# A change to a kernel

A Trainium2 kernel in raw Bass. Each change is traced through the code before it is run; then its result is given, and at the end why.

## The inputs

From the reference program:

~~~python
kernel_name = 'mk_perceiver_d4_seqx_r4_76f787'
~~~

The reference program's inputs, by name, type and shape:

~~~text
x: float32 [1, 128, 256]
ctx_1024: float32 [1, 12544, 256]
mask_BxS2_bf1: bool [1, 12544]
L0_xattn_Wq: float32 [256, 256]
L0_xattn_bq: float32 [256]
L0_xattn_Wk: float32 [256, 256]
L0_xattn_bk: float32 [256]
L0_xattn_Wv: float32 [256, 256]
L0_xattn_bv: float32 [256]
L0_xattn_Wo: float32 [256, 256]
L0_xattn_bo: float32 [256]
L0_attn_W_q: float32 [256, 256]
L0_attn_W_dkv: float32 [256, 64]
L0_attn_W_uk: float32 [64, 256]
L0_attn_W_uv: float32 [64, 256]
L0_attn_W_o: float32 [256, 256]
L0_attn_ln_gamma: float32 [64]
L0_attn_ln_beta: float32 [64]
L0_ffn_w_gate: float32 [768, 256]
L0_ffn_w_up: float32 [768, 256]
L0_ffn_w_down: float32 [256, 768]
L1_xattn_Wq: float32 [256, 256]
L1_xattn_bq: float32 [256]
L1_xattn_Wk: float32 [256, 256]
L1_xattn_bk: float32 [256]
L1_xattn_Wv: float32 [256, 256]
L1_xattn_bv: float32 [256]
L1_xattn_Wo: float32 [256, 256]
L1_xattn_bo: float32 [256]
L1_attn_w_qkv: float32 [256, 3072]
L1_attn_w_out: float32 [1024, 256]
L1_attn_b_out: float32 [256]
L1_attn_ln_gamma: float32 [256]
L1_attn_ln_beta: float32 [256]
L1_ffn_W1: float32 [8, 256, 1024]
L1_ffn_b1: float32 [8, 1024]
L1_ffn_W2: float32 [8, 1024, 256]
L1_ffn_b2: float32 [8, 256]
L1_ffn_Wr: float32 [256, 8]
L1_ffn_br: float32 [8]
L2_xattn_projection: float32 [64, 256]
L2_attn_Wqkv: float32 [16, 256, 48]
L2_attn_bqkv: float32 [16, 48]
L2_attn_Wout: float32 [256, 256]
L2_attn_bout: float32 [256]
L2_ffn_weight: float32 [256, 256]
L2_ffn_bias: float32 [256]
L3_xattn_Wq: float32 [256, 256]
L3_xattn_bq: float32 [256]
L3_xattn_Wk: float32 [256, 256]
L3_xattn_bk: float32 [256]
L3_xattn_Wv: float32 [256, 256]
L3_xattn_bv: float32 [256]
L3_xattn_Wo: float32 [256, 256]
L3_xattn_bo: float32 [256]
L3_xattn_theta: float32 [16]
L3_xattn_gate: float32 [256]
L3_attn_Wq: float32 [256, 256]
L3_attn_bq: float32 [256]
L3_attn_Wk: float32 [256, 256]
L3_attn_bk: float32 [256]
L3_attn_Wv: float32 [256, 256]
L3_attn_bv: float32 [256]
L3_attn_Wo: float32 [256, 256]
L3_attn_bo: float32 [256]
L3_ffn_Wg: float32 [4, 256]
L3_ffn_bg: float32 [4]
L3_ffn_Wi: float32 [1024, 256]
L3_ffn_Wo: float32 [256, 1024]
L3_ffn_A: float32 [4, 4, 256]
L3_ffn_B: float32 [4, 1024, 4]
~~~

## The kernel

This version passes the check below. Parts that the changes do not touch are left out, as marked.

~~~python
from contextlib import ExitStack
import numpy as np
import concourse.bass as bass
from concourse import mybir
ALU = mybir.AluOpType
ACT = mybir.ActivationFunctionType
F32 = mybir.dt.float32
F32R = mybir.dt.float32r
BF16 = mybir.dt.bfloat16
U8 = mybir.dt.uint8
U32 = mybir.dt.uint32
AX_X = mybir.AxisListType.X
P = 128
S = 128
# ... lines 15 to 21 left out
BANK = 512
# ... lines 23 to 63 left out
def constants():
    p = np.arange(P)
    half = DH // 2
    inv_freq = (np.float32(1.0) / np.float32(10000.0) ** (np.arange(half, dtype=np.float32) / np.float32(half)))
    angle = np.arange(S, dtype=np.float32)[None, :] * inv_freq.astype(np.float32)[(p % DH) % half][:, None]
    sign = np.where(p % DH < half, -1.0, 1.0)[:, None]
    high = 390656.0 * 256
    fill = np.where(p == 0, high, np.where(p == 1, 1e8 - high, 0.0))[:, None] * np.ones((1, P))
    made = {
        "identity": np.eye(P), "ones": np.ones((P, P)), "fill": fill,
        "causal": np.where(p[None, :] > p[:, None], NEG, 0.0), "causal_T": np.where(p[:, None] > p[None, :], NEG, 0.0),
        "rope_cos": np.cos(angle), "rope_sin": np.sin(angle) * sign,
        "head16": p[:, None] // 16 == np.arange(8)[None, :], "head32": p[:, None] // 32 == np.arange(4)[None, :],
        "neg_half": np.full((P, 1), -0.5),
        "turned": (p % DH < 2)[:, None],
        "turn_sign": np.where(p % DH == 0, -1.0, np.where(p % DH == 1, 1.0, 0.0))[:, None],
    }
    return np.concatenate([np.asarray(made[n], np.float32) for n, _ in CONSTS], axis=1)
class Order:
    def __init__(self, eng, sem):
        self.eng, self.sem, self.n = eng, sem, 0
    def after(self, ins):
        self.n += 1
        ins.then_inc(self.sem, 1)
        self.eng.wait_ge(self.sem, self.n)
class Layer:
    def __init__(self, net, name):
        self.net, self.nc, self.name = net, net.nc, name
        self.sems = {}
        self.ctx = ExitStack()
    def __getitem__(self, name):
        if name not in self.sems:
            self.sems[name] = self.nc.alloc_semaphore(f"{self.name}_{name}")
        return self.sems[name]
    def sb(self, name, shape, dt=F32):
# ... lines 99 to 104 stand in the diff
    def __exit__(self, *exc):
        self.ctx.close()
        if exc[0] is None:
            self.nc.clear_and_free_semaphores(list(self.sems.values()))
            self.nc.all_engine_barrier()
class Net:
    def __init__(self, nc, ctx, ins):
        self.nc, self.ins = nc, ins
        self.const_at, n = columns(CONSTS)
        self.const_sb = ctx.enter_context(nc.sbuf_tensor("consts", [P, n], F32))
        self.ident_bf = ctx.enter_context(nc.sbuf_tensor("ident_bf", [P, P], BF16))
        self.causal_bf = ctx.enter_context(nc.sbuf_tensor("causal_bf", [P, 4, P], BF16))
        self.causal_T_bf = ctx.enter_context(nc.sbuf_tensor("causal_T_bf", [P, 4, P], BF16))
        self.zeros_bf = ctx.enter_context(nc.sbuf_tensor("zeros_bf", [P, BANK], BF16))
        self.spread = ctx.enter_context(nc.sbuf_tensor("spread", [2 * H, H, 32], F32R))
        self.x = ctx.enter_context(nc.sbuf_tensor("x_rows", [S, D], F32))
        self.kv = ctx.enter_context(nc.sbuf_tensor("feature_sums", [64, D + 1], F32))
        self.turn = ctx.enter_context(nc.sbuf_tensor("turn", [P, 24], F32))
        self.arena = ctx.enter_context(nc.sbuf_tensor("weights", [P, ARENA], F32))
        self.loaded = [nc.alloc_semaphore(f"{n}_weights_loaded") for n in LAYERS]
        self.first_loaded = nc.alloc_semaphore("x_and_consts_loaded")
        self.second_part_loaded = nc.alloc_semaphore("L0_xattn_second_part_loaded")
    def const(self, name):
        a, b = self.const_at[name]
        return self.const_sb[:, a:b]
    def w(self, layer, name, **split):
        at = weights_at(layer)
        a, b = columns(PACKS[layer])[0][name]
        v = self.arena[:, at + a:at + b]
        return v.rearrange("p (c n) -> p c n", **split) if split else v
    def load_weights(self, eng, k):
        if k < len(LAYERS) and LAYERS[k] not in IN_PARTS:
            n, at = columns(PACKS[LAYERS[k]])[1], weights_at(LAYERS[k])
            eng.dma_start(self.arena[:, at:at + n], self.ins[f"pack_{LAYERS[k]}"]).then_inc(self.loaded[k], 16)
# ... lines 139 to 150 left out
    def __init__(self, L, bank=7):
        self.L, self.net, self.bank = L, L.net, bank
# ... lines 153 to 161 left out
        L, x = self.L, self.net.x
# ... lines 163 to 166 left out
        L = self.L
# ... lines 168 to 171 left out
        L = self.L
# ... lines 173 to 178 left out
        L = self.L
# ... lines 180 to 185 left out
        L = self.L
# ... lines 187 to 191 left out
        self.L, self.tag, self.src, self.C, self.dst, self.bank = L, tag, src, C, dst, bank
    def tensor(self, pe, ready, n=1):
        L, C = self.L, self.C
# ... lines 195 to 200 left out
        L, C = self.L, self.C
# ... lines 202 to 214 left out
def project_T(pe, out, xT, W, cols):
    C = W.shape[1]
    for c in range(C):
        last = pe.matmul(out, W[:, c, cols], xT[:, c, :], start=c == 0, stop=c == C - 1, skip_group_check=True)
# ... lines 219 to 223 left out
class SelfAttention:
# ... lines 225 to 227 left out
        self.L, self.dh, self.scale, self.causal, self.units = L, dh, scale, causal, units
# ... lines 229 to 238 left out
    def spread_vector(self, dve, u, qT):
        L, per = self.L, P // self.dh
        if u >= 2:
            dve.wait_ge(L["scores_ready"], u - 1)
        mask = L.net.const("head16" if self.dh == 16 else "head32")
        for b in range(self.blocks):
            last = dve.tensor_tensor(self.q_heads[:, u % 2, b * per:(b + 1) * per, :],
                                     times(qT[:, u * self.blocks + b, :], per), wide(mask, S), ALU.mult)
        last.then_inc(L["q_heads_ready"], 1)
    def scores(self, pe, u):
        L, per, bank = self.L, P // self.dh, u % 2 * 2
        pe.wait_ge(L["q_heads_ready"], u + 1)
        if u >= 2:
            pe.wait_ge(L[self.BANK_FREED], u - 1)
        for g in range(2):
            if self.causal:
                pe.matmul(L.ps[:, bank + g, :], L.net.ident_bf[:, :],
                          L.net.causal_bf[:, :, :].rearrange("p a b -> p (a b)"), start=True, stop=False,
                          skip_group_check=True)
            for h in range(4 * g, 4 * g + 4):
                last = pe.matmul(L.ps[:, bank + g, h % 4 * S:(h % 4 + 1) * S], self.q_heads[:, u % 2, h, :],
                                 self.kT[:, u * self.blocks + h // per, :], start=h % 4 == 0 and not self.causal,
                                 stop=h % 4 == 3, skip_group_check=True)
        last.then_inc(L["scores_ready"], 1)
    def output(self, pe, u):
        L, dh = self.L, self.dh
        pe.wait_ge(L["pT_ready_act"], u + 1)
        pe.wait_ge(L["pT_ready_dve"], u + 1)
        for h in range(self.HEADS):
            at = (u * self.HEADS + h) * dh
            last = pe.matmul(L.ps[:, u % 2 * 2, h * dh:(h + 1) * dh], self.pT[:, u % 2, h, :], self.v[:, at:at + dh],
                             start=h == 0, stop=h == self.HEADS - 1, skip_group_check=True)
        last.then_inc(L["out_in_psum"], 1)
    def tensor(self, pe, meanwhile=None):
# ... lines 273 to 278 stand in the diff
                pe.wait_ge(L["pT_ready_act"], u - 1)
                pe.wait_ge(L["pT_ready_dve"], u - 1)
            for h in range(self.HEADS):
# ... lines 282 to 294 stand in the diff
            if u < self.units:
                act.wait_ge(L["centred"], u + 1)
                p = self.p[:, u % 2, :, :]
                act.activation(p, p, ACT.Exp, scale=self.scale).then_inc(L["p_ready"], 1)
            if u:
                v, b = u - 1, 4 + (u - 1) % 2 * 2
                act.wait_ge(L["pT_in_psum"], v + 1)
                if v >= 2:
                    act.wait_ge(L["out_in_psum"], v - 1)
                act.activation(self.pT[:, v % 2, 0:4, :], L.ps[:, b, :].rearrange("p (h n) -> p h n", h=4),
                               ACT.Copy).then_inc(L["pT_ready_act"], 1)
    def divide(self, dve, u):
        L, dh, width = self.L, self.dh, self.HEADS * self.dh
        dve.wait_ge(L["out_in_psum"], u + 1)
        dve.tensor_tensor(self.out[:, u * width:(u + 1) * width].rearrange("p (h n) -> p h n", n=dh),
                          L.ps[:, u % 2 * 2, 0:width].rearrange("p (h n) -> p h n", n=dh),
                          wide(self.den[:, u % 2, 1, :], dh), ALU.mult).then_inc(L["attended"], 1)
    def vector(self, dve, qT):
        L, o = self.L, self.L.order(dve, "attention_dve")
        for u in range(self.units + 1):
            if u < self.units:
                dve.wait_ge(L["scores_ready"], u + 1)
                o.after(dve.tensor_reduce(self.mx[:, u % 2, :], self.scores_psum(u), AX_X, ALU.max))
                if u >= 2:
                    dve.wait_ge(L["pT_in_psum"], u - 1)
                dve.tensor_tensor(self.p[:, u % 2, :, :], self.scores_psum(u), wide(self.mx[:, u % 2, :], S),
                                  ALU.subtract).then_inc(L["centred"], 1)
                if u + 2 < self.units:
                    self.spread_vector(dve, u + 2, qT)
            if u:
                v, b = u - 1, 5 + (u - 1) % 2 * 2
                den = self.den[:, v % 2, :, :]
                dve.wait_ge(L["p_ready"], v + 1)
                o.after(dve.tensor_reduce(den[:, 0, :], self.p[:, v % 2, :, :], AX_X, ALU.add))
# ... lines 329 to 335 left out
class TransposedSelfAttention(SelfAttention):
    BANK_FREED = "centred"
    def output(self, pe, u):
        L, dh = self.L, self.dh
        pe.wait_ge(L["pT_ready"], u + 1)
        for h in range(self.HEADS):
            at, q = (u * self.HEADS + h) * dh, h % 4 * dh
            last = pe.matmul(L.ps[q:q + dh, 4, h // 4 * S:(h // 4 + 1) * S], self.v[:, at:at + dh],
                             self.pT[:, u % 2, h, :], start=True, stop=True, skip_group_check=True)
        last.then_inc(L["out_in_psum"], 1)
    def tensor(self, pe, features):
        L = self.L
# ... lines 348 to 367 left out
        L = self.L
# ... lines 369 to 387 left out
        L, o = self.L, self.L.order(dve, "attention_dve")
# ... lines 389 to 422 left out
    at, bank, before, used = {}, [], [], {}
# ... lines 424 to 441 left out
class CrossAttention:
    PIECES = 9
    PIECE_OPS = 7
    def __init__(self, L, causal=False, masked=False, turned=False, dequantizing=False):
        self.L, self.net, self.nc, self.dequantizing = L, L.net, L.nc, dequantizing
# ... lines 447 to 493 left out
        L = self.L
# ... lines 495 to 498 left out
    def pack_keys(self, sp, m, quarter):
        L, s = self.L, m % 3
# ... lines 501 to 506 left out
        sp.dma_start(self.k_packed[s][0:32, quarter, :, :].rearrange("p d t -> p (d t)").bitcast(F32),
                     self.k_ring[own, m % K_RING, 0, :, :].rearrange("p d t -> p (d t)").bitcast(F32))\
          .then_inc(L[f"packed{s}_{quarter}"], 16)
        sp.dma_start(self.k_packed[s][32:96, quarter, :, :].rearrange("p d t -> p (d t)").bitcast(F32),
                     self.k_ring[own, m % K_RING, :, :, :].rearrange("p a d t -> p a (d t)").bitcast(F32))\
          .then_inc(L[f"packed{s}_{quarter}"], 16)
    def load_key_mask(self, act, m):
        L, s = self.L, m % 3
# ... lines 515 to 518 left out
        L, s = self.L, n % 2
# ... lines 520 to 525 left out
        L = self.L
# ... lines 527 to 530 left out
        L, tail = self.L, slice(96, P)
# ... lines 532 to 540 left out
        L = self.L
# ... lines 542 to 553 left out
        L = self.L
# ... lines 555 to 561 left out
        L = self.L
# ... lines 563 to 573 left out
        L, ins = self.L, self.net.ins
# ... lines 575 to 610 left out
        L, xnT = self.L, self.norm.xnT
# ... lines 612 to 619 left out
    def pe_project(self, pe, n, part):
        if n >= NCHUNK:
            return
        L, x, (wk, wv) = self.L, self.ctx_halves[n % 3], self.w_halves
# ... lines 624 to 637 left out
        for a, b, e in terms:
            start, stop = (a, b, e) == terms[0], (a, b, e) == terms[-1]
            if part < 2:
                d = part
                last = pe.matmul(L.ps[:, KV_BANK, d * KEYS:(d + 1) * KEYS], wk[:, b, e, d * P:(d + 1) * P],
                                 x[:, a, e, :], start=start, stop=stop, skip_group_check=True)
            else:
                t = part - 2
                last = pe.matmul(L.ps[:, self.v_bank(n), t * D:(t + 1) * D], x[:, a, e, t * P:(t + 1) * P], wv[:, b, e, :],
                                 start=start, stop=stop, skip_group_check=True)
        if part % 2:
            last.then_inc(L["k_in_psum" if part == 1 else "v_in_psum"], 1)
    def pe_batch(self, pe, step, d):
# ... lines 651 to 653 left out
        L, batch, slot, bank = self.L, 2 * n + d, n % K_RING, self.L.ps[:, M_BANK:M_BANK + 4, :]
# ... lines 655 to 660 left out
        for strips in ((0, 1), (2, 3)) if step < LAG else ((0, 1, 2, 3),):
            if batch:
                pe.wait_ge(L["batch_reduced"], 2 * (batch - 1) + strips[-1] // 2 + 1)
            if self.masked:
                for r in strips:
                    own = slice(32 * r, 32 * r + 2)
                    pe.matmul(bank[:, r, :], self.fill_terms[own, :], times(self.fill_rows[n % 2][own, :], 2), start=True,
                              stop=False, tile_position=(32 * r, 0), skip_group_check=True)
            for k in range(2):
                for r in strips:
                    own = slice(32 * r, 32 * r + 32)
                    last = pe.matmul(bank[:, r, k * KEYS:(k + 1) * KEYS], self.q_hi[own, 8 * d + 2 * r + k, :],
                                     self.k_ring[own, slot, 0, d, :], start=not self.masked, stop=not cornered,
                                     tile_position=(32 * r, 0), skip_group_check=True)
                    if k and r % 2 and not cornered:
                        last.then_inc(L["batch_scored"], 1)
        if cornered:
            for r in range(4):
                for k in range(2):
                    last = pe.matmul(bank[:, r, (k + 1) * KEYS - P:(k + 1) * KEYS], self.net.ident_bf[:, :],
                                     self.net.causal_bf[:, 0, :], start=False, stop=True, skip_group_check=True)
# ... lines 682 to 684 left out
        L, bank = self.L, E_BANK[unit]
# ... lines 686 to 689 left out
        elif bank in E_BANKS:
# ... lines 691 to 693 left out
    def pe_unit(self, pe, m, u):
        if not 0 <= m < NCHUNK:
            return
        L, s, half, quarter = self.L, m % 3, u // 4, u % 4
        unit = E_AT["scores", m, u]
        bank = E_BANK[unit]
# ... lines 700 to 704 left out
        if half == 0:
            pe.wait_ge(L[f"packed{s}_{quarter}"], 32 * (m // 3 + 1))
# ... lines 707 to 710 left out
        if cornered:
            pe.matmul(L.ps[:, bank, :], self.net.ident_bf[:, :],
                      self.net.causal_T_bf[:, :, :].rearrange("p a b -> p (a b)"), start=True, stop=False,
                      skip_group_check=True)
        for d in range(DC):
            pair = quarter + 4 * d
            last = pe.matmul(L.ps[:, bank, d * 2 * S:(d + 1) * 2 * S],
                             self.k_packed[s][:, quarter, d, half * P:(half + 1) * P],
                             q[:, 2 * pair:2 * pair + 2, :].rearrange("p h n -> p (h n)"), start=not cornered,
                             stop=True, skip_group_check=True)
        last.then_inc(L["e_filled"], 1)
    def pe_turned(self, pe, b):
        L, unit = self.L, E_AT["turned", b]
# ... lines 724 to 727 left out
    def pe_factor(self, pe, b):
        L, unit = self.L, E_AT["factor", b]
        pe.wait_ge(L["e_drained"], E_AT["turned", b] + 1)
        self.pe_bank_free(pe, unit)
        for i in range(4):
            last = pe.matmul(L.ps[:, E_BANK[unit], i * S:(i + 1) * S],
                             self.net.spread[:, 4 * i:4 * i + 4, :].rearrange("p h n -> p (h n)"),
                             self.stage_T[0:2 * H, :], start=True, stop=True, skip_group_check=True)
        last.then_inc(L["e_filled"], 1)
    def pe_attend(self, pe, m, half):
        if not 0 <= m < NCHUNK:
            return
        L, t = self.L, 2 * m + half
# ... lines 741 to 743 left out
        for h in range(H):
            q, col = h % 4 * 32, h // 4 * S
            at = h % 8 // 2 * 4 + h // 8 * 2 + h % 2
            last = pe.matmul(L.ps[q:q + DH + 1, ACC_BANK, col:col + S], self.v_ring[:, m % V_RING, half, h, :],
                             self.p[t % P_RING][:, at, :], start=False, stop=True, skip_group_check=True)
        last.then_inc(L["tile_attended"], 1)
    def tensor(self, pe):
        L = self.L
# ... lines 752 to 755 left out
        pe.matmul(L.ps[:, ACC_BANK, :], self.net.zeros_bf[:, 0:P], self.net.zeros_bf[:, :], start=True, stop=True,
                  skip_group_check=True)
# ... lines 758 to 834 left out
        L, t, quarter = self.L, 2 * m + u // 4, u % 4
# ... lines 836 to 845 left out
        L = self.L
# ... lines 847 to 856 left out
        L = self.L
# ... lines 858 to 864 left out
        L, unit = self.L, E_AT["turned", b]
# ... lines 866 to 870 left out
        L, unit = self.L, E_AT["factor", b]
# ... lines 872 to 879 left out
        L, net = self.L, self.net
# ... lines 881 to 888 left out
        L = self.L
# ... lines 890 to 897 left out
        L, c = self.L, n % 3
# ... lines 899 to 904 left out
        L = self.L
# ... lines 906 to 911 left out
        L = self.L
# ... lines 913 to 915 left out
        L = self.L
# ... lines 917 to 958 left out
    def gpsimd(self, pool):
        L, ones = self.L, self.net.const("ones")
# ... lines 961 to 975 left out
        def split_keys(n):
# ... lines 977 to 982 left out
            if old >= 0:
                for quarter in range(4):
                    pool.wait_ge(L[f"packed{old % 3}_{quarter}"], 32 * (old // 3 + 1))
# ... lines 986 to 1008 left out
        L = self.L
# ... lines 1010 to 1028 left out
        L, tn = self.L, self.net.turn
# ... lines 1030 to 1041 left out
        L, batch = self.L, 2 * n + d
# ... lines 1043 to 1048 left out
        L, stage, first = self.L, self.stage, b % 2
# ... lines 1050 to 1068 left out
        L, acc = self.L, self.L.ps[:, ACC_BANK, :]
# ... lines 1070 to 1075 left out
        L = self.L
# ... lines 1077 to 1089 left out
        L, net = self.L, self.net
# ... lines 1091 to 1159 left out
        self.L, self.net = L, L.net
    def tensor(self, pe, n, banks):
        name, row_blocks = self.SHAPES[n]
        w = self.net.w(QUANTIZED, name, c=row_blocks)
        for k in range(12):
            r, c = k % row_blocks, k // row_blocks
            last = pe.transpose(self.L.ps[:, banks[k // 4], k % 4 * P:(k % 4 + 1) * P], w[:, r, c * P:(c + 1) * P],
                                self.net.const("identity"))
        last.then_inc(self.L["w_in_psum"], 1)
    def scalar(self, act, n, banks):
        w = self.net.w(QUANTIZED, self.SHAPES[n][0])
        act.wait_ge(self.L["w_in_psum"], n + 1)
        for k in range(3):
            last = act.activation(w[:, k * BANK:(k + 1) * BANK], self.L.ps[:, banks[k], :], ACT.Copy)
        last.then_inc(self.L["w_turned"], 1)
class LatentAttention:
    RANK = 64
    TURNED_IN = ((4, 5, 6), (0, 3, 7), (1, 3, 4))
    def __init__(self, L):
        self.L, self.net, self.norm = L, L.net, NormRows(L)
        sb = L.sb
        self.turned = TurnedWeights(L)
        self.qT, self.kT = sb("qT", [P, DC, S]), sb("kT", [P, DC, S])
        self.turned_part = sb("turned_part", [P, DC, S])
        self.lat = sb("lat", [S, self.RANK])
        self.latT = sb("latT", [self.RANK, S])
        self.lat_stats = sb("lat_stats", [S, 12])
        self.v, self.o = sb("v", [S, D]), sb("o", [S, D])
        self.oT = sb("oT", [P, DC, S])
        self.att = SelfAttention(L, DH, DH ** -0.5, True, 2, self.kT, self.v, self.o)
        self.attended = Transposed(L, "oT", self.o, DC, self.oT, 5)
    def w(self, name, **split):
        return self.net.w(self.L.name, name, **split)
    def sync(self, sp):
        self.net.load_weights(sp, LAYERS.index(self.L.name) + 1)
    def tensor(self, pe):
# ... lines 1196 to 1201 stand in the diff
        for bank, name in ((1, "W_q"), (2, "W_q_swapped")):
            for c in range(DC):
                last = project_T(pe, L.ps[:, bank, c * S:(c + 1) * S], xnT, self.w(name, c=DC),
                                 slice(c * P, (c + 1) * P))
            last.then_inc(L["q_in_psum"], 1)
        pe.wait_ge(L["lat_ready"], 1)
        pe.transpose(L.ps[0:n, 3, 0:S], self.lat[:, :], self.net.const("identity")).then_inc(L["latT_in_psum"], 1)
        pe.wait_ge(L["latT_ready"], 1)
        pe.wait_ge(L["w_turned"], 1)
        for bank, name in ((4, "W_uk"), (5, "W_uk_swapped")):
            for c in range(DC):
                last = pe.matmul(L.ps[:, bank, c * S:(c + 1) * S], self.w(name)[0:n, c * P:(c + 1) * P],
                                 self.latT[:, :], start=c == 0, stop=c == 1, skip_group_check=True)
            last.then_inc(L["k_in_psum"], 1)
        pe.matmul(L.ps[:, 6, 0:D], self.latT[:, :], self.w("W_uv")[0:n, :], start=True, stop=True)\
          .then_inc(L["v_in_psum"], 1)
        self.turned.tensor(pe, 1, self.TURNED_IN[1])
        pe.wait_ge(L["qk_ready"], 2)
        pe.wait_ge(L["v_ready"], 1)
# ... lines 1221 to 1228 stand in the diff
        self.turned.scalar(act, 0, self.TURNED_IN[0])
        act.wait_ge(L["latT_in_psum"], 1)
        act.activation(self.latT[:, :], L.ps[0:self.RANK, 3, 0:S], ACT.Copy).then_inc(L["latT_ready"], 1)
        act.wait_ge(L["v_in_psum"], 1)
        act.activation(self.v[:, :], L.ps[:, 6, 0:D], ACT.Copy).then_inc(L["v_ready"], 1)
        self.turned.scalar(act, 1, self.TURNED_IN[1])
        self.att.scalar(act)
        self.turned.scalar(act, 2, self.TURNED_IN[2])
        self.attended.scalar(act)
    def gpsimd(self, pool):
        L, st = self.L, self.lat_stats
        self.norm.gpsimd(pool)
        pool.wait_ge(L["lat_var_ready"], 1)
        pool.tensor_scalar(st[:, 8:9], st[:, 7:8], 1e-5, None, ALU.add).then_inc(L["lat_rstd_ready"], 1)
        pool.wait_ge(L["lat_rstd_ready"], 1)
        pool.tensor_tensor(st[:, 9:10], st[:, 8:9], self.net.const("neg_half"), ALU.pow)\
            .then_inc(L["lat_rstd_ready"], 1)
    def rotate(self, dve, o, out, banks):
        ps, net = self.L.ps, self.net
        straight = ps[:, banks[0], 0:DC * S].rearrange("p (c n) -> p c n", c=DC)
        swapped = ps[:, banks[1], 0:DC * S].rearrange("p (c n) -> p c n", c=DC)
        o.after(dve.tensor_tensor(self.turned_part[:, :, :], swapped, times(net.const("rope_sin"), DC), ALU.mult))
        o.after(dve.tensor_tensor(out[:, :, :], straight, times(net.const("rope_cos"), DC), ALU.mult))
        return dve.tensor_tensor(out[:, :, :], out[:, :, :], self.turned_part[:, :, :], ALU.add)
    def vector(self, dve):
        L, net, st = self.L, self.net, self.lat_stats
        self.norm.vector(dve)
        net.wait_weights(dve, L.name)
        o = L.order(dve, "latent_dve")
        dve.wait_ge(L["lat_in_psum"], 1)
        o.after(dve.tensor_copy(self.lat[:, :], L.ps[:, 0, 0:self.RANK]))
        o.after(dve.bn_stats(st[:, 0:6], self.lat[:, :]))
        dve.bn_aggr(st[:, 6:8], st[:, 0:6]).then_inc(L["lat_var_ready"], 1)
        dve.wait_ge(L["lat_rstd_ready"], 2)
        o.after(dve.tensor_scalar(self.lat[:, :], self.lat[:, :], st[:, 6:7], st[:, 9:10], ALU.subtract, ALU.mult))
        o.after(dve.tensor_tensor(self.lat[:, :], self.lat[:, :], self.w("ln_gamma"), ALU.mult))
        dve.tensor_tensor(self.lat[:, :], self.lat[:, :], self.w("ln_beta"), ALU.add).then_inc(L["lat_ready"], 1)
        dve.wait_ge(L["q_in_psum"], 2)
        self.rotate(dve, o, self.qT, (1, 2)).then_inc(L["qk_ready"], 1)
        dve.wait_ge(L["qk_ready"], 1)
        for u in range(2):
            self.att.spread_vector(dve, u, self.qT)
        dve.wait_ge(L["k_in_psum"], 2)
        self.rotate(dve, o, self.kT, (4, 5)).then_inc(L["qk_ready"], 1)
        self.att.vector(dve, self.qT)
        dve.wait_ge(L["y_in_psum"], 1)
        o.after(dve.tensor_tensor(net.x[:, :], net.x[:, :], L.ps[:, 6, 0:D], ALU.add))
class CausalAttention:
    def __init__(self, L):
        self.L, self.net, self.norm = L, L.net, NormRows(L)
        sb = L.sb
        self.qT, self.kT = sb("qT", [P, DC, S]), sb("kT", [P, DC, S])
        self.v, self.o = sb("v", [S, D]), sb("o", [S, D])
        self.oT = sb("oT", [P, DC, S])
        self.att = SelfAttention(L, DH, DH ** -0.5, True, 2, self.kT, self.v, self.o)
        self.attended = Transposed(L, "oT", self.o, DC, self.oT, 5)
    def w(self, name, **split):
        return self.net.w(self.L.name, name, **split)
    def sync(self, sp):
        self.net.load_weights(sp, LAYERS.index(self.L.name) + 1)
    def gpsimd(self, pool):
# ... lines 1290 to 1296 stand in the diff
            for c in range(DC):
                at = part * D + c * P
                last = project_T(pe, L.ps[:, 4 + part, c * S:(c + 1) * S], xnT, self.w("Wqk", c=DC),
# ... lines 1300 to 1311 stand in the diff
        self.net.wait_weights(act, L.name)
        act.wait_ge(L["qk_in_psum"], 2)
        for c in range(DC):
            act.activation(self.kT[:, c, :], L.ps[:, 5, c * S:(c + 1) * S], ACT.Identity,
                           bias=self.w("bqk")[:, DC + c:DC + c + 1]).then_inc(L["kT_ready"], 1)
        self.att.scalar(act)
        self.attended.scalar(act)
    def vector(self, dve):
        L, net = self.L, self.net
        self.norm.vector(dve)
        net.wait_weights(dve, L.name)
        o = L.order(dve, "latent_dve")
        dve.wait_ge(L["qk_in_psum"], 1)
        for c in range(DC):
            o.after(dve.tensor_scalar(self.qT[:, c, :], L.ps[:, 4, c * S:(c + 1) * S], self.w("bqk")[:, c:c + 1],
                                      None, ALU.add))
        for u in range(2):
            self.att.spread_vector(dve, u, self.qT)
        dve.wait_ge(L["v_in_psum"], 1)
        dve.tensor_tensor(self.v[:, :], L.ps[:, 6, 0:D], self.w("bv"), ALU.add).then_inc(L["v_ready"], 1)
        self.att.vector(dve, self.qT)
        dve.wait_ge(L["y_in_psum"], 1)
        o.after(dve.tensor_tensor(net.x[:, :], net.x[:, :], L.ps[:, 6, 0:D], ALU.add))
        o.after(dve.tensor_tensor(net.x[:, :], net.x[:, :], self.w("bout"), ALU.add))
class FeatureSums:
    M = 64
    TILES = 7
    CHUNKS = NT // TILES
    SHARES = {"L0_ffn": (0, 3), "L1_attn": (3, 4), "L2_xattn": (7, 7)}
    RING = 4
    def __init__(self, L):
        self.L, self.net = L, L.net
        self.first, self.count = self.SHARES[L.name]
        ring = min(self.RING, self.count)
# ... lines 1346 to 1356 left out
        L, n, c = self.L, self.TILES, i % self.RING
# ... lines 1358 to 1370 left out
    def start(self, pe):
        pe.matmul(self.L.ps[:, 7, :], self.net.zeros_bf[:, 0:P], self.net.zeros_bf[:, :], start=True, stop=True,
                  skip_group_check=True)
    def logits(self, pe, i):
        L, M, c = self.L, self.M, i % self.RING
# ... lines 1376 to 1380 left out
        for k in range(self.TILES):
            for e in range(DC):
                last = pe.matmul(L.ps[:, 6, k * M:(k + 1) * M], self.ctxT[c][:, e, k * P:(k + 1) * P],
                                 self.projection[:, e, :], start=k == 0 and e == 0, stop=e == 1, skip_group_check=True)
        last.then_inc(L["logits_in_psum"], 1)
    def exponents(self, act, i):
        L = self.L
# ... lines 1388 to 1392 left out
    def sums(self, pe, i):
        L, M, c = self.L, self.M, i % self.RING
# ... lines 1395 to 1398 left out
        for k in range(self.TILES):
            last = pe.matmul(L.ps[0:M, 7, 0:D + 1], self.rf[i % 2][:, k * M:(k + 1) * M], self.ctx[c][:, k, :],
                             start=False, stop=True, skip_group_check=True)
        last.then_inc(L["chunk_summed"], 1)
    def add(self, dve):
        L, kv, part = self.L, self.net.kv[:, :], self.L.ps[0:self.M, 7, 0:D + 1]
# ... lines 1405 to 1415 left out
        self.L, self.net, self.norm = L, L.net, NormRows(L, bank=4)
# ... lines 1417 to 1437 left out
        L, st = self.L, self.y_stats
# ... lines 1439 to 1446 left out
        L, xnT, IC = self.L, self.norm.xnT, self.IC
# ... lines 1448 to 1452 left out
        for bank in range(2 * IC // 4):
# ... lines 1454 to 1468 left out
        L = self.L
# ... lines 1470 to 1480 left out
        L, net, st = self.L, self.net, self.y_stats
# ... lines 1482 to 1504 left out
class AbsoluteMaximum:
    def __init__(self, L, scales, bank):
        self.L, self.scales, self.bank = L, scales, bank
    def tensor(self, pe, k):
        L = self.L
        pe.wait_ge(L["row_absmax_ready"], k + 1)
        pe.matmul(L.ps[:, self.bank, 0:P], self.scales[:, k, 0:1].broadcast_to([P, P]), L.net.const("identity"),
                  start=True, stop=True, skip_group_check=True).then_inc(L["absmax_in_psum"], 1)
    def vector(self, dve, o, k, src):
        L, sc = self.L, self.scales
# ... lines 1515 to 1519 left out
    I = 768
    IC = I // P
    def __init__(self, L):
        self.L, self.net, self.norm = L, L.net, NormRows(L)
        sb, I = L.sb, self.I
# ... lines 1525 to 1543 left out
        L, f = self.L, self.features
# ... lines 1545 to 1549 left out
        for bank, name in ((2, "w_up"), (4, "w_gate")):
# ... lines 1551 to 1567 left out
        L, f = self.L, self.features
# ... lines 1569 to 1577 left out
        L = self.L
# ... lines 1579 to 1581 left out
        L, sc = self.L, self.scales
# ... lines 1583 to 1589 left out
        L, net, I = self.L, self.net, self.I
# ... lines 1591 to 1601 left out
        o.after(dve.tensor_scalar(sig, sig, 65535.0, 1.0 / 65536.0, ALU.min, ALU.mult))
        o.after(dve.tensor_tensor(self.gate[:, :], self.gate[:, :], sig, ALU.mult))
        self.quantize(dve, o, 3, self.gate[:, :], self.gate[:, :])
        dve.wait_ge(L["quantized"], 4)
        o.after(dve.tensor_tensor(self.gate[:, :], self.gate[:, :], self.up[:, :], ALU.mult))
        self.quantize(dve, o, 4, self.gate[:, :], self.gate[:, :])
        self.features.add(dve)
        dve.wait_ge(L["y_in_psum"], 1)
        o.after(dve.tensor_tensor(net.x[:, :], net.x[:, :], L.ps[:, 0, 0:D], ALU.add))
    def norm_rows(self, dve):
        self.norm.vector(dve)
        dve.wait_ge(self.L["xn_ready"], 1)
class ExpertLayer:
    E, HID = 8, 1024
    HC = HID // P
    def __init__(self, L):
        self.L, self.net, self.norm = L, L.net, NormRows(L)
        sb, E = L.sb, self.E
        self.W1 = sb("W1", [P, E, DC, self.HID])
        self.W2 = sb("W2", [P, E, self.HC, D])
        self.hT = [sb(f"hT{c}", [P, self.HC, S]) for c in range(2)]
        self.route = sb("route", [S, 8, E])
        self.col = sb("col", [S, 4])
        self.route_T = sb("route_T", [E, S])
    def sync(self, sp):
        L, E, ins = self.L, self.E, self.net.ins
        w1 = ins["experts_W1"].rearrange("e (c p) n -> p e c n", p=P)
        w2 = ins["experts_W2"].rearrange("e (c p) n -> p e c n", p=P)
        for e in range(E):
            sp.dma_start(self.W1[:, e, :, :], w1[:, e, :, :]).then_inc(L[f"W1_loaded{e}"], 16)
            sp.dma_start(self.W2[:, e, :, :], w2[:, e, :, :]).then_inc(L[f"W2_loaded{e}"], 16)
        self.net.load_weights(sp, LAYERS.index(L.name) + 1)
    def gpsimd(self, pool):
# ... lines 1635 to 1641 stand in the diff
        def hidden(e):
            pe.wait_ge(L[f"W1_loaded{e}"], 16)
            if e >= 2:
                pe.wait_ge(L["hidden_ready"], (e - 1) * self.HC)
            for b in range(self.HC):
                last = project_T(pe, L.ps[:, e % 2 * 2 + b // 4, b % 4 * S:(b % 4 + 1) * S], xnT,
                                 self.W1[:, e, :, :], slice(b * P, (b + 1) * P))
                if b % 4 == 3:
                    last.then_inc(L["hidden_in_psum"], 1)
        def output(e):
            pe.wait_ge(L[f"W2_loaded{e}"], 16)
            pe.wait_ge(L["hidden_ready"], (e + 1) * self.HC)
            if e >= 2:
                pe.wait_ge(L["expert_added"], e - 1)
            project(pe, L.ps[:, 4 + e % 2, 0:D], self.hT[e % 2], self.W2[:, e, :, :], slice(0, D))\
                .then_inc(L["expert_in_psum"], 1)
        hidden(0)
        pe.wait_ge(L["route_ready"], 1)
        pe.transpose(L.ps[0:E, 7, 0:S], self.route[:, 3, :], self.net.const("identity"))\
          .then_inc(L["route_T_in_psum"], 1)
        pe.wait_ge(L["route_T_ready"], 1)
        pe.matmul(L.ps[:, 6, 0:D], self.route_T[:, :], self.net.w(L.name, "b2")[0:E, :], start=True, stop=True)\
          .then_inc(L["b2_in_psum"], 1)
        for e in range(E):
            if e + 1 < E:
                hidden(e + 1)
            output(e)
    def scalar(self, act):
        L, E = self.L, self.E
        self.norm.scalar(act)
        self.net.wait_weights(act, L.name)
        act.wait_ge(L["logits_centred"], 1)
        act.activation(self.route[:, 3, :], self.route[:, 3, :], ACT.Exp).then_inc(L["route_exp_ready"], 1)
# ... lines 1675 to 1686 left out
        L, net, E, r = self.L, self.net, self.E, self.route
# ... lines 1688 to 1711 left out
        self.L, self.net, self.turn = L, L.net, L.net.turn
# ... lines 1713 to 1717 left out
        L, tn = self.L, self.turn
# ... lines 1719 to 1724 left out
        L, tn = self.L, self.turn
# ... lines 1726 to 1745 left out
        L, tn, net = self.L, self.turn, self.net
# ... lines 1747 to 1759 left out
        self.L, self.net, self.norm = L, L.net, NormRows(L, bank=4)
# ... lines 1761 to 1775 left out
        L, M, f = self.L, self.M, self.features
# ... lines 1777 to 1796 left out
        L, M, f = self.L, self.M, self.features
# ... lines 1798 to 1805 left out
            f.exponents(act, i)
            if i == 3:
                self.turn.scalar(act)
    def vector(self, dve):
        L, net = self.L, self.net
        self.norm.vector(dve)
        o = L.order(dve, "feature_dve")
        self.turn.vector_angles(dve, o)
        self.turn.vector_factors(dve, o)
        self.features.add(dve)
        dve.wait_ge(L["y_in_psum"], 1)
        o.after(dve.tensor_scalar(self.norm_col[:, 0:1], L.ps[:, 5, D:D + 1], 1e-6, None, ALU.add))
        o.after(dve.reciprocal(self.norm_col[:, 1:2], self.norm_col[:, 0:1]))
        o.after(dve.scalar_tensor_tensor(net.x[:, :], L.ps[:, 5, 0:D], self.norm_col[:, 1:2], net.x[:, :], ALU.mult,
                                         ALU.add))
class Float8Layer:
    MOST = 448.0
    def __init__(self, L):
        self.L, self.net, self.norm = L, L.net, NormRows(L)
        sb = L.sb
        self.scales = sb("scales", [P, 2, 8])
        self.absmax = AbsoluteMaximum(L, self.scales, 1)
        self.work = sb("work", [P, DC * D])
        self.unit = sb("unit", [P, DC * D])
        self.wq = sb("wq", [P, DC * D], BF16)
        self.xq = sb("xq", [P, DC * S], BF16)
        self.y16 = sb("y16", [S, D], BF16)
        self.y = sb("y", [S, D])
    def sync(self, sp):
        self.net.load_weights(sp, LAYERS.index(self.L.name) + 1)
    def gpsimd(self, pool):
        L = self.L
        self.norm.gpsimd(pool)
    def scalar(self, act):
# ... lines 1840 to 1852 stand in the diff
        self.absmax.vector(dve, o, k, src)
        o.after(dve.tensor_scalar(sc[:, k, 2:3], sc[:, k, 1:2], 1e-12, None, ALU.max))
        o.after(dve.reciprocal(sc[:, k, 3:4], sc[:, k, 2:3]))
        o.after(dve.tensor_scalar(sc[:, k, 4:5], sc[:, k, 3:4], self.MOST, self.MOST, ALU.mult, ALU.min))
        o.after(dve.reciprocal(sc[:, k, 5:6], sc[:, k, 4:5]))
        o.after(dve.tensor_scalar(work, src, sc[:, k, 4:5], self.MOST, ALU.mult, ALU.min))
        o.after(dve.tensor_scalar(work, work, -self.MOST, None, ALU.max))
        o.after(dve.tensor_scalar(unit.bitcast(U32), work.bitcast(U32), 0x7F800000, None, ALU.bitwise_and))
        o.after(dve.tensor_scalar(unit, unit, 2.0 ** -6, 1.5 * 2.0 ** 20, ALU.max, ALU.mult))
        o.after(dve.tensor_tensor(work, work, unit, ALU.add))
        dve.tensor_tensor(out, work, unit, ALU.subtract).then_inc(L["quantized"], 1)
    def vector(self, dve):
        L, net, sc = self.L, self.net, self.scales
        self.norm.vector(dve)
        net.wait_weights(dve, L.name)
        o = L.order(dve, "float8_dve")
        self.quantize(dve, o, 0, self.wq[:, :], net.w(L.name, "weight"))
        dve.wait_ge(L["quantized"], 1)
        dve.wait_ge(L["xnT_ready"], 1)
        self.quantize(dve, o, 1, self.xq[:, :], self.norm.xnT[:, :, :].rearrange("p c n -> p (c n)"))
        o.after(dve.tensor_tensor(sc[:, 0, 6:7], sc[:, 0, 5:6], sc[:, 1, 5:6], ALU.mult))
        dve.wait_ge(L["y_in_psum"], 1)
        o.after(dve.scalar_tensor_tensor(self.y[:, :], L.ps[:, 0, 0:D], sc[:, 0, 6:7], net.w(L.name, "bias"),
                                         ALU.mult, ALU.add))
        o.after(dve.tensor_copy(self.y16[:, :], self.y[:, :]))
        o.after(dve.tensor_tensor(net.x[:, :], net.x[:, :], self.y16[:, :], ALU.add))
class LinearAttention:
    def __init__(self, L):
        self.L, self.net, self.norm = L, L.net, NormRows(L)
        sb = L.sb
        self.qkvT = sb("qkvT", [P, 3, DC, S])
        self.small = sb("small", [P, 2, DC, S])
        self.sums = sb("sums", [P, 2, DC])
        self.y = sb("y", [S, D])
    def sync(self, sp):
        self.net.load_weights(sp, LAYERS.index(self.L.name) + 1)
    def gpsimd(self, pool):
# ... lines 1890 to 1896 stand in the diff
            for c in range(DC):
# ... lines 1898 to 1906 stand in the diff
        act.wait_ge(L["small_ready"], 1)
        act.activation(self.small[:, :, :, :], self.small[:, :, :, :], ACT.Exp).then_inc(L["small_exp_ready"], 1)
        act.wait_ge(L["y_ready"], 1)
        act.activation(self.y[:, :], self.y[:, :], ACT.Gelu_apprx_tanh).then_inc(L["gelu_ready"], 1)
    def vector(self, dve):
        L, net, t = self.L, self.net, self.qkvT
        self.norm.vector(dve)
        net.wait_weights(dve, L.name)
        o = L.order(dve, "linear_dve")
        for k in range(3):
            dve.wait_ge(L["qkv_in_psum"], k + 1)
            for c in range(DC):
                o.after(dve.tensor_scalar(t[:, k, c, :], L.ps[:, k, c * S:(c + 1) * S],
                                          net.w(L.name, "bqkv")[:, k * DC + c:k * DC + c + 1], None, ALU.add))
        dve.tensor_scalar(self.small[:, :, :, :], t[:, 0:2, :, :], 0.0, None, ALU.min).then_inc(L["small_ready"], 1)
        dve.wait_ge(L["small_exp_ready"], 1)
        flat = lambda a: a.rearrange("p k c n -> p (k c n)")
        o.after(dve.tensor_scalar(flat(self.small[:, :, :, :]), flat(self.small[:, :, :, :]), -1.0, None, ALU.add))
        o.after(dve.scalar_tensor_tensor(flat(t[:, 0:2, :, :]), flat(t[:, 0:2, :, :]), 0.0,
                                         flat(self.small[:, :, :, :]), ALU.max, ALU.add))
        o.after(dve.tensor_scalar(flat(t[:, 0:2, :, :]), flat(t[:, 0:2, :, :]), 1.0, None, ALU.add))
        o.after(dve.tensor_reduce(self.sums[:, 0, :], t[:, 1, :, :], AX_X, ALU.add))
        o.after(dve.tensor_tensor(t[:, 2, :, :], t[:, 1, :, :], t[:, 2, :, :], ALU.mult))
        o.after(dve.tensor_reduce(self.sums[:, 1, :], t[:, 2, :, :], AX_X, ALU.add))
        for c in range(DC):
            o.after(dve.tensor_scalar(t[:, 1, c, :], t[:, 0, c, :], self.sums[:, 0, c:c + 1], 1e-6, ALU.mult, ALU.add))
        o.after(dve.reciprocal(t[:, 1, :, :], t[:, 1, :, :]))
        for c in range(DC):
            last = dve.scalar_tensor_tensor(t[:, 0, c, :], t[:, 0, c, :], self.sums[:, 1, c:c + 1], t[:, 1, c, :],
                                            ALU.mult, ALU.mult)
        last.then_inc(L["attended"], 1)
        dve.wait_ge(L["y_in_psum"], 1)
        dve.tensor_tensor(self.y[:, :], L.ps[:, 3, 0:D], net.w(L.name, "bo"), ALU.add).then_inc(L["y_ready"], 1)
        dve.wait_ge(L["gelu_ready"], 1)
        o.after(dve.tensor_tensor(net.x[:, :], net.x[:, :], self.y[:, :], ALU.add))
class AdaptedExpertLayer:
    E, HID, R = 4, 1024, 4
    HC = HID // P
    def __init__(self, L):
        self.L, self.net, self.norm = L, L.net, NormRows(L)
        sb, E, F = L.sb, self.E, self.HID
        self.base = sb("base", [S, F])
        self.lowT = sb("lowT", [P, S])
        self.adapted = [sb(f"adapted{c}", [S, F]) for c in range(2)]
        self.weighted = [sb(f"weighted{c}", [S, F]) for c in range(2)]
        self.h = sb("h", [S, F])
        self.hT = sb("hT", [P, self.HC, S])
        self.route = sb("route", [S, 4, E])
        self.ahead = sb("ahead", [S, E, E])
        self.col = sb("col", [S, 4])
        self.h_turned = Transposed(L, "hT", self.h, self.HC, self.hT, 4)
    def w(self, name, **split):
        return self.net.w(self.L.name, name, **split)
    def sync(self, sp):
        pass
    def gpsimd(self, pool):
        L = self.L
        self.norm.gpsimd(pool)
        pool.memset(self.h[:, :], 0.0).then_inc(L["h_summed"], 1)
        for e in range(self.E):
            pool.wait_ge(L["weighted_ready"], e + 1)
            pool.wait_ge(L["h_summed"], e + 1)
            pool.tensor_tensor(self.h[:, :], self.h[:, :], self.weighted[e % 2][:, :], ALU.add)\
# ... lines 1970 to 1976 stand in the diff
        project_T(pe, L.ps[:, 7, 0:S], xnT, self.w("A", c=DC), slice(0, P)).then_inc(L["low_in_psum"], 1)
        for b in range(2):
            project(pe, L.ps[:, 4 + b, :], xnT, self.w("Wi", c=DC), slice(b * BANK, (b + 1) * BANK))\
                .then_inc(L["base_in_psum"], 1)
# ... lines 1981 to 1986 stand in the diff
                last = pe.matmul(L.ps[:, e % 2 * 2 + b, :], self.lowT[rows_e, :],
# ... lines 1988 to 1994 stand in the diff
        L = self.L
        self.norm.scalar(act)
        act.wait_ge(L["low_in_psum"], 1)
        act.activation(self.lowT[:, :], L.ps[:, 7, 0:S], ACT.Copy).then_inc(L["lowT_ready"], 1)
        act.wait_ge(L["logits_centred"], 1)
        act.activation(self.route[:, 1, :], self.route[:, 1, :], ACT.Exp).then_inc(L["route_exp_ready"], 1)
        act.wait_ge(L["base_in_psum"], 2)
        act.activation(self.base[:, :], L.ps[:, 4:6, :].rearrange("p b n -> p (b n)"), ACT.Copy)\
           .then_inc(L["base_ready"], 1)
        act.wait_ge(L["route_ready"], 1)
        for e in range(self.E):
            act.wait_ge(L["adapted_ready"], e + 1)
            if e >= 2:
                act.wait_ge(L["h_summed"], e)
            act.activation(self.weighted[e % 2][:, :], self.adapted[e % 2][:, :], ACT.Relu,
                           scale=self.route[:, 3, e:e + 1]).then_inc(L["weighted_ready"], 1)
        self.h_turned.scalar(act)
    def vector(self, dve):
        L, net, E, r = self.L, self.net, self.E, self.route
        self.norm.vector(dve)
        net.wait_weights(dve, L.name)
        o = L.order(dve, "adapted_dve")
        dve.wait_ge(L["logits_in_psum"], 1)
        o.after(dve.tensor_tensor(r[:, 0, :], L.ps[:, 6, 0:E], self.w("bg"), ALU.add))
        o.after(dve.tensor_reduce(self.col[:, 0:1], r[:, 0, :], AX_X, ALU.max))
        dve.tensor_scalar(r[:, 1, :], r[:, 0, :], self.col[:, 0:1], None, ALU.subtract)\
           .then_inc(L["logits_centred"], 1)
        dve.wait_ge(L["route_exp_ready"], 1)
        o.after(dve.tensor_reduce(self.col[:, 1:2], r[:, 1, :], AX_X, ALU.add))
        o.after(dve.reciprocal(self.col[:, 2:3], self.col[:, 1:2]))
        o.after(dve.tensor_scalar(r[:, 2, :], r[:, 1, :], self.col[:, 2:3], None, ALU.mult))
        o.after(dve.memset(self.ahead[:, :, :], 0.0))
        for e in range(E):
# ... lines 2028 to 2045 left out
def kernel_body(nc, ins, out):
    with ExitStack() as ctx:
        net = Net(nc, ctx, ins)
        with Layer(net, "setup") as L:
            block = L.ctx.enter_context(nc.Block())
            @block.sync
            def _(sp):
# ... lines 2053 to 2056 left out
            def _(pool):
                pool.memset(net.zeros_bf[:, :], 0.0)
# ... lines 2059 to 2081 left out
        with Layer(net, "end") as L:
            block = L.ctx.enter_context(nc.Block())
            @block.sync
            def _(sp):
# ... lines 2086 to 2099 left out
def packed(g):
    def xattn(n, turn):
        w = (lambda a: a) if n == "L0_xattn" else (lambda a: a.T)
        got = {k: rows(w(g(f"{n}_{k}"))) for k in ("Wq", "Wk", "Wv", "Wo")}
# ... lines 2104 to 2141 left out
def laid_out(inputs):
# ... lines 2143 to 2156 left out
    for layer, parts in packed(g).items():
        for name, n in PACKS[layer]:
            assert parts[name].shape == (P, n), (layer, name, parts[name].shape)
        arrays[f"pack_{layer}"] = np.concatenate([parts[name] for name, _ in PACKS[layer]], axis=1)
# ... lines 2161 to 2172 left out
~~~

## The check

Each version is built for the chip and then run in the instruction-level simulator with its race detector on. The run must end, and the outputs must be finite and agree with the reference within bounds. A version can fail by a data race, a semaphore race, a deadlock, NaN or inf, wrong values, a read of memory that it has not written, or a refusal by the build. The simulator fills memory that was never written with NaN and refuses most reads of bytes that still belong to an earlier tile.

## Change 1, to the kernel above

~~~diff
--- before.py
+++ after.py
@@ -99,6 +99,10 @@
         return self.ctx.enter_context(self.nc.sbuf_tensor(f"{self.name}_{name}", shape, dt))
     def order(self, eng, name):
         return Order(eng, self[name])
+    def keep_busy(self, pe, bank, n):
+        for _ in range(n):
+            pe.matmul(self.ps[:, bank, :], self.net.zeros_bf[:, 0:P], self.net.zeros_bf[:, :], start=True, stop=True,
+                      skip_group_check=True)
     def __enter__(self):
         self.ps = self.ctx.enter_context(self.nc.psum_tensor(f"{self.name}_ps", [P, 8, BANK], F32))
         return self
@@ -273,6 +277,7 @@
         L = self.L
         self.scores(pe, 0)
         self.scores(pe, 1)
+        L.keep_busy(pe, 7, 5)
         for u in range(self.units):
             pe.wait_ge(L["p_ready"], u + 1)
             if u >= 2:
@@ -282,13 +287,18 @@
                 last = pe.transpose(L.ps[:, 4 + u % 2 * 2 + h // 4, h % 4 * S:(h % 4 + 1) * S],
                                     self.p[:, u % 2, h, :], L.net.const("identity"))
             last.then_inc(L["pT_in_psum"], 1)
+            L.keep_busy(pe, 7 if u == 0 else 1, 4)
             if u:
                 self.output(pe, u - 1)
                 if u + 1 < self.units:
                     self.scores(pe, u + 1)
         if meanwhile:
             meanwhile()
+        else:
+            L.keep_busy(pe, 1, 8)
         self.output(pe, self.units - 1)
+        if not meanwhile:
+            L.keep_busy(pe, 1, 2)
     def scalar(self, act):
         L = self.L
         for u in range(self.units + 1):
@@ -1196,6 +1206,7 @@
         L, xnT, n = self.L, self.norm.xnT, self.RANK
         self.turned.tensor(pe, 0, self.TURNED_IN[0])
         self.norm.tensor(pe)
+        L.keep_busy(pe, 0, 3)
         self.net.wait_weights(pe, L.name)
         pe.wait_ge(L["xnT_ready"], 1)
         project(pe, L.ps[:, 0, 0:n], xnT, self.w("W_dkv", c=DC), slice(0, n)).then_inc(L["lat_in_psum"], 1)
@@ -1221,8 +1232,10 @@
         pe.wait_ge(L["w_turned"], 2)
         self.att.tensor(pe, lambda: self.turned.tensor(pe, 2, self.TURNED_IN[2]))
         self.attended.tensor(pe, L["attended"], self.att.units)
+        L.keep_busy(pe, 0, 2)
         self.attended.wait(pe)
         project(pe, L.ps[:, 6, 0:D], self.oT, self.w("W_o", c=DC), slice(0, D)).then_inc(L["y_in_psum"], 1)
+        L.keep_busy(pe, 0, 4)
     def scalar(self, act):
         L = self.L
         self.norm.scalar(act)
@@ -1290,7 +1303,9 @@
         self.norm.gpsimd(pool)
     def tensor(self, pe):
         L, xnT = self.L, self.norm.xnT
+        L.keep_busy(pe, 0, 7)
         self.norm.tensor(pe)
+        L.keep_busy(pe, 0, 3)
         self.net.wait_weights(pe, L.name)
         pe.wait_ge(L["xnT_ready"], 1)
         for part in range(2):
@@ -1300,12 +1315,15 @@
                                  slice(at, at + P))
             last.then_inc(L["qk_in_psum"], 1)
         project(pe, L.ps[:, 6, 0:D], xnT, self.w("Wv", c=DC), slice(0, D)).then_inc(L["v_in_psum"], 1)
+        L.keep_busy(pe, 0, 5)
         pe.wait_ge(L["kT_ready"], DC)
         pe.wait_ge(L["v_ready"], 1)
         self.att.tensor(pe)
         self.attended.tensor(pe, L["attended"], self.att.units)
+        L.keep_busy(pe, 0, 2)
         self.attended.wait(pe)
         project(pe, L.ps[:, 6, 0:D], self.oT, self.w("Wout", c=DC), slice(0, D)).then_inc(L["y_in_psum"], 1)
+        L.keep_busy(pe, 0, 4)
     def scalar(self, act):
         L = self.L
         self.norm.scalar(act)
@@ -1635,7 +1653,9 @@
         self.norm.gpsimd(pool)
     def tensor(self, pe):
         L, xnT, E = self.L, self.norm.xnT, self.E
+        L.keep_busy(pe, 0, 7)
         self.norm.tensor(pe)
+        L.keep_busy(pe, 0, 3)
         self.net.wait_weights(pe, L.name)
         pe.wait_ge(L["xnT_ready"], 1)
         project(pe, L.ps[:, 6, 0:E], xnT, self.net.w(L.name, "Wr", c=DC), slice(0, E)).then_inc(L["logits_in_psum"], 1)
@@ -1840,13 +1860,16 @@
         self.norm.scalar(act)
     def tensor(self, pe):
         L = self.L
+        L.keep_busy(pe, 2, 4)
         self.norm.tensor(pe)
         for k in range(2):
             self.absmax.tensor(pe, k)
+            L.keep_busy(pe, 2, 16 - 4 * k)
         pe.wait_ge(L["quantized"], 2)
         xq = self.xq[:, :].rearrange("p (c n) -> p c n", c=DC)
         project(pe, L.ps[:, 0, 0:D], xq, self.wq[:, :].rearrange("p (c n) -> p c n", c=DC), slice(0, D))\
             .then_inc(L["y_in_psum"], 1)
+        L.keep_busy(pe, 2, 8)
     def quantize(self, dve, o, k, out, src):
         L, sc, n = self.L, self.scales, src.shape[1]
         work, unit = self.work[:, 0:n], self.unit[:, 0:n]
@@ -1890,7 +1913,9 @@
         self.norm.gpsimd(pool)
     def tensor(self, pe):
         L, xnT = self.L, self.norm.xnT
+        L.keep_busy(pe, 4, 7)
         self.norm.tensor(pe)
+        L.keep_busy(pe, 4, 3)
         self.net.wait_weights(pe, L.name)
         pe.wait_ge(L["xnT_ready"], 1)
         for k, name in enumerate(("Wq", "Wk", "Wv")):
@@ -1898,9 +1923,11 @@
                 last = project_T(pe, L.ps[:, k, c * S:(c + 1) * S], xnT, self.net.w(L.name, name, c=DC),
                                  slice(c * P, (c + 1) * P))
             last.then_inc(L["qkv_in_psum"], 1)
+        L.keep_busy(pe, 4, 28)
         pe.wait_ge(L["attended"], 1)
         project(pe, L.ps[:, 3, 0:D], self.qkvT[:, 0, :, :], self.net.w(L.name, "Wo", c=DC), slice(0, D))\
             .then_inc(L["y_in_psum"], 1)
+        L.keep_busy(pe, 4, 10)
     def scalar(self, act):
         L = self.L
         self.norm.scalar(act)
@@ -1970,7 +1997,9 @@
                 .then_inc(L["h_summed"], 1)
     def tensor(self, pe):
         L, xnT, E = self.L, self.norm.xnT, self.E
+        L.keep_busy(pe, 3, 7)
         self.norm.tensor(pe)
+        L.keep_busy(pe, 3, 3)
         self.net.wait_weights(pe, L.name)
         pe.wait_ge(L["xnT_ready"], 1)
         project(pe, L.ps[:, 6, 0:E], xnT, self.w("Wg", c=DC), slice(0, E)).then_inc(L["logits_in_psum"], 1)
@@ -1981,6 +2010,7 @@
         pe.wait_ge(L["lowT_ready"], 1)
         for e in range(E):
             if e >= 2:
+                L.keep_busy(pe, 7, 3)
                 pe.wait_ge(L["adapted_ready"], e - 1)
             rows_e = slice(32 * e, 32 * e + self.R)
             for b in range(2):
@@ -1988,7 +2018,9 @@
                                  self.w("B")[rows_e, b * BANK:(b + 1) * BANK], start=True, stop=True,
                                  tile_position=(32 * e, 0))
             last.then_inc(L["adapter_in_psum"], 1)
+        L.keep_busy(pe, 7, 24)
         self.h_turned.tensor(pe, L["h_summed"], E + 1)
+        L.keep_busy(pe, 7, 2)
         self.h_turned.wait(pe)
         project(pe, L.ps[:, 6, 0:D], self.hT, self.w("Wo", c=self.HC), slice(0, D)).then_inc(L["y_in_psum"], 1)
     def scalar(self, act):
~~~

### Trace

1. The hunks, in order.
 - `Layer.keep_busy`: n matmuls of `zeros_bf` [128x128] by `zeros_bf` [128x512] into one whole bank, start and stop set, no semaphore.
 - `SelfAttention.tensor`: bank 7 x5 after both `scores`; x4 after the transposes, in bank 7 for u=0 and bank 1 for u=1; without `meanwhile`, bank 1 x8 before and x2 after the last `output`.
 - `LatentAttention.tensor`: bank 0 x3, x2, x4.
 - `CausalAttention.tensor`: bank 0 x7, x3, x5, x2, x4.
 - `ExpertLayer.tensor`: bank 0 x7, x3.
 - `Float8Layer.tensor`: bank 2 x4, x16, x12, x8.
 - `LinearAttention.tensor`: bank 4 x7, x3, x28, x10.
 - `AdaptedExpertLayer.tensor`: bank 3 x7, x3; bank 7 x3 for e=2 and e=3, then x24, x2.

2. Is the helper legal? Output is `self.ps[:, bank, :]`, 128 x 512 fp32, which is 2 KiB, one bank. Operands are bf16 in SBUF on 128 partitions. `self.net` is set in `Layer.__init__` and `self.ps` in `__enter__`. `zeros_bf` is filled by `pool.memset(net.zeros_bf[:, :], 0.0)` in the setup layer, which ends in `all_engine_barrier()`. The same operands already serve `FeatureSums.start`. Legal and initialised.

3. What can the helper harm? It clears the written-bits of its bank and overwrites it with zeros. So each call needs three facts: no live data in the bank, no accumulation open there, and no other engine still reading it. The Trainium skill's PSUM page says any two engines in one bank and quadrant at once collide. Between PE matmuls order is settled, except for different row tiles that write one bank: it says they start and complete in program order, so a semaphore on a later matmul also covers the earlier fillers.

4. `SelfAttention`, first call. `scores(0)` fills banks 0,1 and `scores(1)` banks 2,3 (`bank = u % 2 * 2`). The filler is in 7. Who last read 7? In `LatentAttention`, `TURNED_IN[1]` is (0, 3, 7), read by ACT in `turned.scalar(act, 1, ...)`. PE passes `pe.wait_ge(L["w_turned"], 2)` before `self.att.tensor`, and that increment rides on the last of ACT's three in-order copies. The earlier user is the norm (default `bank=7`); PE waited for `xnT_ready`. The norm body is left out, but its xnT result was already consumed by the projections behind that wait. In `CausalAttention` only the norm precedes. Bank 7 is idle.

5. Trip u=0: wait `p_ready` 1, transposes to 4 and 5 (`4 + u % 2 * 2 + h // 4`), increment, then four fillers in 7. ACT reads bank 4 and DVE bank 5 (`b = 5 + (u - 1) % 2 * 2` with v=0). No touch of 7.

6. Trip u=1: wait `p_ready` 2, transposes to 6 and 7. Does a filler strike 7 while DVE reads it for v=1? The filler picks 1 here, since u is not 0. Is bank 1 still being read as unit 0's scores? DVE's max reduction is followed by `o.after`, then the subtract increments `centred` to 1; ACT's `Exp` waits for `centred` 1 and sets `p_ready` 1, which PE has waited for. The body of `scores_psum` is left out, yet its reads all sit before that `centred` increment. Bank 1 is free, and `output(0)` then goes to bank 0, columns 0 to width, not 1.

7. The tail for `CausalAttention`: bank 1 x8, then `output(1)` in bank 2, then bank 1 x2. `divide` reads banks 0 and 2. No reader of 1 remains. For `LatentAttention` `meanwhile` is a lambda, so these calls are skipped. Otherwise the zeros would land on the turned weights in bank 1 (`TURNED_IN[2]` = (1, 3, 4)). The u=1 fillers precede `meanwhile()`, so the weights overwrite zeros and not the reverse.

8. `LatentAttention` bank 0. The x3 come after the norm and before `project(pe, L.ps[:, 0, 0:n], ...)`, whose output starts its own group; turned weights 0 sit in 4,5,6. The x2 come after `attended.tensor`: does DVE still read bank 0 in `divide(0)`? `attended.tensor(pe, L["attended"], self.att.units)` passes n=2, and each `divide` adds 1 on DVE's in-order queue, so value 2 means both reads finished. The wait line itself is left out; its transposes need both halves of `self.o`, which is what ready and n are for. Then `W_o` goes to 6 and the x4 to 0, apart from DVE's read of 6.

9. `CausalAttention` bank 0: q,k in 4,5, v in 6, norm in 7. The x7, x3 and x5 all precede `scores(0)`, the first use of 0. Does zeroing cut the causal seed from its accumulation? Seed and heads are issued together inside `scores`, no filler between. The x2 and x4 follow the same count of 2 on `attended`.

10. `ExpertLayer`: bank 0 is first used by `hidden(0)` (`e % 2 * 2 + b // 4` = 0), later on PE; logits use 6. Nothing live is overwritten.

11. `Float8Layer`: absmax has bank 1, y bank 0, norm 7. Bank 2 has no other writer or reader in the printed lines. The `project` that increments `y_in_psum` keeps its place; behind it DVE reads only bank 0.

12. `LinearAttention`: `k` = 0,1,2 for q,k,v, bank 3 for y, norm `NormRows(L)` in 7. Bank 4 is unshared, even during the x28 while DVE reads 0 to 2.

13. `AdaptedExpertLayer`: bank 3 x10 before any adapter. First adapter into 3 is e=1, b=1, in row tile (32, 0). Could that overlap a filler in another row tile? PE waits `lowT_ready` first, which follows ACT's copy of the later `low` product in 7, so the fillers have finished. Bank 7 then: `act.activation(self.lowT[:, :], L.ps[:, 7, 0:S], ...)` completes before `lowT_ready`, ahead of the e loop, so the x3 at e=2, 3 find it free. Base is in 4,5, `h_turned` has base bank 4 with 8 blocks (4,5), y in 6. The x24 and x2 stay clear.

14. Layer ends: fillers after the last semaphored matmul carry no increment. Can a next-layer reader meet them? Any reader of that bank must wait on a next-layer PE write, which completes after them. No printed DVE or ACT line writes PSUM directly. No wait or increment count changed, so no semaphore race or deadlock appears.

15. The riskiest new accesses are bank 1 at u=1, closed by `pe.wait_ge(L["p_ready"], u + 1)`, and bank 0 after `attended.tensor`, closed by `self.att.units`. No fault was found; the residual risk lies in the left-out norm and `Transposed` bodies. The forecast is a pass.

Verdict before the run: it passes the check (chance of passing: 93 in 100).

### Result

The version passed the check. It also gave the right result on a Trainium2 chip.

## Why change 1 passed

A near version failed with a data race:

~~~text
PsumBankConflict: PSUM bank conflict (core 0): PE WRITE(L0_attn_ps) and the earlier Activation READ(L0_attn_ps) both use PSUM bank 1, partitions 0-31, and nothing orders them: the earlier instruction is Activation instruction #606 and engine PE is only synchronized with Activation instructions through #605.
Prior Instruction I-9345 : ACT Activation wait:S[L0_attn_w_in_psum]>=3 out=[dt.float32@weights_set+5636:[[9736, 128], [1, 512]]] in=[dt.float32@L0_attn_ps_set+512:[[4096, 128], [1, 512]], 0, 1, 0] func=ActivationFunctionType.Copy 
[cut]
~~~

From that version to this one:

~~~diff
--- before.py
+++ after.py
@@ -298,5 +298,6 @@
             L.keep_busy(pe, 1, 8)
         self.output(pe, self.units - 1)
-        L.keep_busy(pe, 1, 2)
+        if not meanwhile:
+            L.keep_busy(pe, 1, 2)
     def scalar(self, act):
         L = self.L
~~~

The riskiest place is the tail of `SelfAttention.tensor`. In `LatentAttention`, `meanwhile` is `self.turned.tensor(pe, 2, self.TURNED_IN[2])`, and `TURNED_IN[2]` is (1, 3, 4). PE puts turned weights in bank 1, and ACT copies them out in `self.turned.scalar(act, 2, ...)` behind `w_in_psum` 3. PE then issues the last `output`, into bank 2. Between `meanwhile()` and `attended.tensor` no printed line makes PE wait for those copies. A filler into bank 1 there would meet ACT's read.

`if not meanwhile:` keeps the two trailing fillers away from that layer, and the `else:` does the same for the eight. `CausalAttention` passes no `meanwhile`, so no turned weights lie in its bank 1.

The near version called `L.keep_busy(pe, 1, 2)` unconditionally. Its message names a PE write to `L0_attn_ps` bank 1 against an ACT Copy that waited `S[L0_attn_w_in_psum]>=3`, reading 512 elements at offset 512, which is bank 1. Instruction #606 is that read, and PE was synchronised only through #605. The message, as cut here, does not print the PE instruction; the differing lines make it the trailing filler.

The four fillers at u=1 come before `meanwhile()`, behind `p_ready` 2, so they precede the turned weights on PE.

The trace in hindsight. The forecast was right. Step 7 decided it: it saw that the `meanwhile` layer skips both tail calls and tied this to bank 1 of `TURNED_IN[2]`. It named the harm as "the zeros would land on the turned weights"; the near run reported the same clash as an unordered PE write against ACT's read. Step 6 closes the bank 1 fillers at u=1 correctly through `centred` 1 and `p_ready` 1, which PE's wait for `p_ready` 2 covers.

Step 15 ranks the u=1 fillers and bank 0 as riskiest, leaving out the guarded tail where the near version failed.

Steps 4 and 8 rest partly on the left-out norm and `Transposed` bodies. The pass settles those doubts for the simulator, and this version's chip run gave the right result.

To carry over. When filler matmuls are added to a routine that several layers share, check for each caller which banks its callback fills and whether PE has waited for the engine that reads them before the filler writes there.
